# A change to a kernel

A Trainium2 kernel in raw Bass. Each change is traced through the code before it is run; then its result is given, and at the end why.

## The inputs

The reference program's inputs, by name, type and shape:

~~~text
x: float32 [32, 64, 512]
ctx_768: float32 [32, 512, 384]
mask_BxS2_bf1: bool [32, 512]
L0_xattn_Wq: float32 [512, 512]
L0_xattn_Wk: float32 [384, 512]
L0_xattn_Wv: float32 [384, 512]
L0_xattn_Wo: float32 [512, 512]
L0_attn_wq: float32 [512, 512]
L0_attn_wk: float32 [512, 512]
L0_attn_wv: float32 [512, 512]
L0_attn_wo: float32 [512, 512]
L0_ffn_w_router: float32 [512]
L0_ffn_W1: float32 [512, 2048]
L0_ffn_b1: float32 [2048]
L0_ffn_W2: float32 [2048, 512]
L0_ffn_b2: float32 [512]
~~~

## The kernel

This version passes the check below. Parts that the changes do not touch are left out, as marked.

~~~python
from contextlib import ExitStack
import numpy as np
import concourse.bass as bass
from concourse import mybir
F32 = mybir.dt.float32
F32R = mybir.dt.float32r
U8 = mybir.dt.uint8
ALU = mybir.AluOpType
ACT = mybir.ActivationFunctionType
AX_X = mybir.AxisListType.X
P = 128
HEADS = 16
# ... lines 13 to 24 left out
def perceiver_layer(nc, x, ctxT, mask, wq, wk, wv, wo, aq, ak, av, ao, router, w1, b1, w2, b2,
                    cos_tab, sin_tab, causal, same_in, before_in, slot_in, out):
    B, SQ, D = x.shape
    _, C, SK = ctxT.shape
    HD = D // HEADS
    DT, CT, KT = D // P, C // P, SK // P
    G = B * SQ // P
    BPG = P // SQ
    CH = 4
    NCH = G // CH
    PAIRS = HEADS // 2
    SCALE = float(HD) ** -0.5
# ... lines 37 to 39 left out
    with stack:
        def sem(name):
            return stack.enter_context(nc.semaphore(name))
        s_stood = sem("stood")
        def settle(eng):
            eng.sem_inc(s_stood, 1)
        psum = stack.enter_context(nc.psum_tensor("psum", [P, 8, 512], F32))
        bank = [psum[:, i, :] for i in range(8)]
        def at_least(eng, sem, value):
            if not isinstance(value, int) or value > 0:
                eng.wait_ge(sem, value)
        always = Map(nc, nc.sbuf_base)
        tok = always("tok", [P, G, D], F32)
# ... lines 53 to 58 left out
        mv3, rs3 = always("mv3", [P, G, 2], F32), always("rs3", [P, G], F32)
        base = always.at
        m = Map(nc, base)
        wk_h, wk_l = m("wk_h", [P, CT, D], F32R), m("wk_l", [P, CT, D], F32R)
        wv_h, wv_l = m("wv_h", [P, CT, D], F32R), m("wv_l", [P, CT, D], F32R)
        wo_at = m.at
        wo_h, wo_l = m("wo_h", [P, DT, D], F32R), m("wo_l", [P, DT, D], F32R)
        after_xw = m.at
        wq_r = m("wq_r", [P, DT, D], F32)
        wq_h, wq_l = m("wq_h", [P, DT, D], F32R), m("wq_l", [P, DT, D], F32R)
        wk_r, wv_r = m("wk_r", [P, CT, D], F32), m("wv_r", [P, CT, D], F32)
        wo_r = m("wo_r", [P, DT, D], F32)
        xn = m("xn", [P, CH, D], F32)
        xnT_h, xnT_l = m("xnT_h", [P, DT, CH * P], F32R), m("xnT_l", [P, DT, CH * P], F32R)
        end1 = m.at
        s_w = [sem(f"p1_wq{k}") for k in range(DT)]
        s_wkv = [sem(f"p1_w{i}") for i in range(3)]
        s_x0 = [sem(f"p1_x0_{t}") for t in range(CH)]
        s_x = [sem(f"p1_x{i}") for i in range(NCH)]
        s_id = sem("p1_id")
        s_eps = sem("p1_eps")
        s_st, s_var, s_sd, s_rs, s_xn = sem("p1_st"), sem("p1_var"), sem("p1_sd"), sem("p1_rs"), sem("p1_xn")
        s_tr, s_hi, s_lo, s_q, s_qe = sem("p1_tr"), sem("p1_hi"), sem("p1_lo"), sem("p1_q"), sem("p1_qe")
        s_wh, s_wl = sem("p1_wh"), sem("p1_wl")
        s_pw = sem("p1_pw")
# ... lines 84 to 92 stand in the diff
        rsum, rinv = m("rsum", [P, 4], F32), m("rinv", [P, 4], F32)
        assert m.at >= end1, (m.at, end1)
        qz_h, qz_l = m("qz_h", [P, 2, DT, 2, SQ], F32R), m("qz_l", [P, 2, DT, 2, SQ], F32R)
        mask8 = m("mask8", [P, BPG, SK], U8)
        mbias = m("mbias", [P, BPG, SK], F32)
        ctx_at = m.at
        ctx_r = m("ctx_r", [P, CT, SK], F32)
# ... lines 100 to 105 stand in the diff
        s_xr = sem("p2_xres")
        s_z = sem("p2_zero")
        s_cx = sem("p2_cx")
        s_qz = sem("p2_qz")
        s_qd = [sem(f"p2_qd{i}") for i in range(2)]
        s_kk = [sem(f"p2_kk{i}") for i in range(2)]
        s_mb = sem("p2_mb")
# ... lines 113 to 145 stand in the diff
                pe.wait_ge(s_cx, g * (2 * BPG) + 2 * b + 2)
            if not (first and k < 2):
                pe.wait_ge(s_KVl, g * SPT + k - 1)
            for c in range(CT):
                if KV_ORDER[k % TILES][0] == "K":
                    parts = ((wk_h, ctx_h), (wk_l, ctx_h), (wk_h, ctx_l))
                    ops = [(w[:, c, t * P:(t + 1) * P], y[:, b % 2, c, :]) for w, y in parts]
                else:
                    parts = ((ctx_h, wv_h), (ctx_h, wv_l), (ctx_l, wv_h))
                    ops = [(y[:, b % 2, c, t * P:(t + 1) * P], w[:, c, :]) for y, w in parts]
                for i, (stat, mov) in enumerate(ops):
                    ins = pe.matmul(kv_bank(k)[:], stat, mov, start=(c == 0 and i == 0),
                                    stop=(c == CT - 1 and i == PRODUCTS - 1))
            ins.then_inc(s_KV, 1)
        def pe_slot(pe, g, j, first=False, last=False, tail=False):
            s = g * SPT + j
            b, p = j // PAIRS, j % PAIRS
            if not tail:
                if p % 4 == 0:
                    pe.wait_ge(s_qz, g * (BPG * 16) + b * 16 + (p // 4 + 1) * 8)
                    pe.wait_ge(s_qd[p // 4], (g * BPG + b) * 32 + 32)
                if p % 2 == 0:
                    pe.wait_ge(s_kk[p // 2 % 2], moved(g, b * TILES + p) + 64)
                if not (first and j < 2):
                    pe.wait_ge(s_mx, s - 1)
                for q in (qz_h, qz_l):
                    ins = pe.matmul(S_bank[j % 2][:], q[:, p % 2, p // 2, :, :].rearrange("p a b -> p (a b)"),
                                    KK[:, p, :], start=(q is qz_h), stop=(q is qz_l))
# ... lines 174 to 181 stand in the diff
                        ins = pe.matmul(Wo_bank[:], o[:, n, :, :].rearrange("p a b -> p (a b)"), w[:, n, :],
                                        start=(n == 0 and i == 0), stop=(n == DT - 1 and i == PRODUCTS - 1))
                ins.then_inc(s_Wo, 1)
            if not (first and j == 0) and not (tail and j > 0):
                pe.wait_ge(s_pn, s)
                if not (first and j <= 2):
                    pe.wait_ge(s_Tl, s - 2)
                for kt in range(KT):
# ... lines 190 to 243 stand in the diff
            dve.bn_stats(st1[:], tok[:, bass.ds(g - 1, 1), :].rearrange("p a n -> p (a n)")).then_inc(s3_st, 1)
            dve.wait_ge(s3_st, g)
            settle(dve)
            dve.bn_aggr(mv1[:, 0, :], st1[:]).then_inc(s3_ag, 1)
            dve.wait_ge(s3_ag, g)
            dve.tensor_reduce(mv3[:, bass.ds(g - 1, 1), :].rearrange("p a n -> p (a n)"),
                              mv1[:].rearrange("p a n -> p n a"), AX_X, ALU.max).then_inc(s3_mv, 1)
        def layer_norm(dve, t):
            at_least(dve, s3_xn, t)
            dve.tensor_copy(cur[:, 0:2], mv3[:, bass.ds(t, 1), :].rearrange("p a b -> p (a b)"))
            dve.tensor_copy(cur[:, 2:3], rs3[:, bass.ds(t, 1)]).then_inc(s3_cu, 1)
            dve.wait_ge(s3_cu, t + 1)
            dve.tensor_scalar(xn3[:], tok[:, bass.ds(t, 1), :].rearrange("p a n -> p (a n)"), cur[:, 0:1],
                              cur[:, 2:3], ALU.subtract, ALU.mult).then_inc(s3_xn, 1)
        def dve_slot(dve, g, j, first=False, last=False, tail=False):
            s = g * SPT + j
            c = slice(j % 4, j % 4 + 1)
            if not tail:
                dve.wait_ge(s_S, s + 1)
                if not (first and j < 2):
                    dve.wait_ge(s_T, s - 1)
                if j % PAIRS == 0:
                    dve.wait_ge(s_mb, g * BPG + j // PAIRS + 1)
                settle(dve)
                dve.tensor_tensor_reduce(prob[:, j % 2, :], S_bank[j % 2][:], mbias[:, j // PAIRS, :], 1.0,
# ... lines 269 to 296 stand in the diff
            n = g * BPG + b
            if not (first and b == 0):
                sp.wait_ge(s_cx, n * 2)
            settle(sp)
            sp.dma_start(ctx_r[:], ctxT[bass.ds(n, 1), :, :].rearrange("a (t p) n -> p (a t) n", p=P))\
                .then_inc(s_raw, 16)
            if not first:
                sp.wait_ge(s_mb, n - 1)
            settle(sp)
            sp.dma_start(mask8[:, b % BPG, :], mask[bass.ds(n, 1), :].broadcast_to([P, SK])).then_inc(s_mraw[b % BPG], 16)
        def sp_keys(sp, g, k):
            sp.wait_ge(s_KVl, g * SPT + k + 1)
            t = KV_ORDER[k % TILES][1]
            settle(sp)
            for rows, part, place in ((UPPER, k_hi, KK[UPPER, 2 * t, :]), (LOWER, k_hi, KK[LOWER, 2 * t + 1, :]),
                                      (UPPER, k_lo, KK[LOWER, 2 * t, :]), (LOWER, k_lo, KK[UPPER, 2 * t + 1, :])):
                sp.dma_start(place.bitcast(F32), part[rows, t % 2, :].bitcast(F32)).then_inc(s_kk[t % 2], 16)
        def sp_queries(sp, g, b, half):
            sp.wait_ge(s_qz, (g * BPG + b) * 16 + half * 8 + 4)
            t = slice(2 * half, 2 * half + 2)
            settle(sp)
            for pl, rows, other in ((0, UPPER, LOWER), (1, LOWER, UPPER)):
                sp.dma_start(qz_h[other, pl, t, :, :].rearrange("p a b c -> p (a b c)").bitcast(F32),
                             qz_h[rows, pl, t, :, :].rearrange("p a b c -> p (a b c)").bitcast(F32))\
                    .then_inc(s_qd[half], 16)
        def sp_tile(sp, g, first, last):
            if not last:
# ... lines 324 to 330 left out
            if not first:
                sp.wait_ge(s_x1, g + 1)
            settle(sp)
            sp.dma_start(xres[:], xt[:, bass.ds(g, 1), :]).then_inc(s_xr, 16)
            if not last:
# ... lines 336 to 338 left out
            if not last:
# ... lines 340 to 343 left out
        def pool_ctx(pool, g, b, first):
            n = g * BPG + b
            pool.wait_ge(s_raw, n * 16 + 16)
            if not (first and b == 0):
                pool.wait_ge(s_qz, (n - 1) * 16 + 8)
            if not (first and b < 2):
                pool.wait_ge(s_KV, (n - 1) * TILES)
            settle(pool)
            pool.tensor_scalar(ctx_h[:, b % 2, :, :], ctx_r[:], 1.0, None, ALU.mult).then_inc(s_cx, 1)
            pool.wait_ge(s_cx, n * 2 + 1)
            settle(pool)
            pool.tensor_tensor(ctx_l[:, b % 2, :, :], ctx_r[:], ctx_h[:, b % 2, :, :].bitcast(F32),
                               ALU.subtract).then_inc(s_cx, 1)
        def pool_q(pool, g, b, half, first, last):
            n = g * BPG + b
            if not (first and b == 0):
                pool.wait_ge(s_S, n * PAIRS - 4 + 4 * half)
            qt = tok[:, bass.ds(g, 1), :].rearrange("p a (n b q) -> p (a n) b q", n=DT, b=BPG)
            t = slice(2 * half, 2 * half + 2)
            for low in (0, 1):
                for r in range(4):
                    rows = slice(r * HD, (r + 1) * HD)
                    src, dst = qt[rows, t, b, :], qz_h[rows, r // 2, t, r % 2, :]
                    if low or r:
                        pool.wait_ge(s_qz, n * 16 + half * 8 + 4 * low + r)
                    elif half == 0:
                        pool.wait_ge(s_mb, n + 1)
                    elif not last or b < BPG - 1:
                        pool.wait_ge(s_cx, n * 2 + 4)
                    settle(pool)
                    if low:
                        ins = pool.tensor_tensor(qz_l[rows, r // 2, t, r % 2, :], src, dst.bitcast(F32), ALU.subtract)
                    else:
                        ins = pool.tensor_copy(dst, src)
                    ins.then_inc(s_qz, 1)
        def pool_mask(pool, g, b, first):
            n = g * BPG + b
            pool.wait_ge(s_mraw[b], g * 16 + 16)
            if not first:
                pool.wait_ge(s_mx, (n - 1) * PAIRS)
            if not (first and b == 0):
# ... lines 385 to 398 stand in the diff
                tile(g, False, False)
            tile(G - 1, False, True)
        m = Map(nc, base)
        raw3 = m("raw3", [P, 3, DT, D], F32)
        assert m.at <= wo_at
        m = Map(nc, ctx_at)
        qw_h, qw_l = m("aq_h", [P, DT, D], F32R), m("aq_l", [P, DT, D], F32R)
        kw_h = m("ak_h", [P, DT, D], F32R)
        rope = m("rope", [P, 2, HD], F32)
        cmask = m("cmask", [P, SQ], F32)
        assert m.at <= ctx_end
        s3_w = [sem(f"p3_w{i}") for i in range(4)]
# ... lines 411 to 414 left out
        xn_at = PT_end - 4 * (D + 16)
        m = Map(nc, xn_at)
        cur = m("cur", [P, 3], F32)
        xn3 = m("xn3", [P, D], F32)
        xn_end = m.at
        assert m.at <= PT_end
        with nc.Block() as block:
            @block.sync
            def _(sp):
                for t in range(CH):
                    sp.dma_start(tok[:, t, :], xt[:, t, :]).then_inc(s_x0[t], 16)
                for c in range(1, NCH):
                    sp.dma_start(tok[:, c * CH:(c + 1) * CH, :], xt[:, c * CH:(c + 1) * CH, :]).then_inc(s_x[c], 16)
                for i, (r, w) in enumerate(((wk_r, wk), (wv_r, wv), (wo_r, wo))):
# ... lines 429 to 433 left out
            def _(pool):
# ... lines 435 to 441 left out
                def split(i, r, h, l):
# ... lines 443 to 445 left out
                    pool.tensor_tensor(l[:], r[:], h[:].bitcast(F32), ALU.subtract).then_inc(s_pw, 1)
# ... lines 447 to 457 left out
            def _(dve):
                def deviations(c):
                    for t in range(CH):
                        dve.wait_ge(s_x[c] if c else s_x0[t], 16)
                        dve.bn_stats(stats[:, t, :], tok[:, c * CH + t, :]).then_inc(s_st, 1)
# ... lines 463 to 470 left out
                def normalize(c):
                    if c >= 1:
                        dve.wait_ge(s_tr, DT * c)
                    for t in range(CH):
                        dve.tensor_scalar(xn[:, t, :], tok[:, c * CH + t, :], mv[:, t, 0:1], rstd[:, t:t + 1],
                                          ALU.subtract, ALU.mult).then_inc(s_xn, 1)
                def low(c, k):
                    dve.wait_ge(s_hi, DT * c + k + 1)
                    dve.tensor_tensor(xnT_l[:, k, :], bank[k][:], xnT_h[:, k, :].bitcast(F32),
                                      ALU.subtract).then_inc(s_lo, 1)
                deviations(0)
                normalize(0)
                for k in range(DT):
                    dve.wait_ge(s_wh, k + 1)
                    dve.tensor_tensor(wq_l[:, k, :], wq_r[:, k, :], wq_h[:, k, :].bitcast(F32),
                                      ALU.subtract).then_inc(s_wl, 1)
                    low(0, k)
                deviations(1)
                normalize(1)
                for c in range(1, NCH):
                    low(c, 0)
                    low(c, 1)
# ... lines 493 to 495 left out
                    low(c, 2)
                    low(c, 3)
            @block.scalar
            def _(act):
# ... lines 500 to 502 left out
                def deviation(c):
                    act.wait_ge(s_var, CH * (c + 1))
                    act.activation(rstd[:], mv[:, :, 1], ACT.Sqrt, bias=epsb[:]).then_inc(s_sd, 1)
                def high(c, k):
# ... lines 507 to 509 left out
                    act.activation(xnT_h[:, k, :], bank[k][:], ACT.Copy).then_inc(s_hi, 1)
                deviation(0)
                for k in range(DT):
                    act.wait_ge(s_w[k], 16)
                    act.activation(wq_h[:, k, :], wq_r[:, k, :], ACT.Copy).then_inc(s_wh, 1)
# ... lines 515 to 517 left out
                for c in range(NCH):
# ... lines 519 to 524 left out
                    for mt in range(DT):
                        act.activation(
                            tok[:, c * CH:(c + 1) * CH, mt * P:(mt + 1) * P],
                            bank[4 + mt][:].rearrange("p (t n) -> p t n", t=CH), ACT.Copy).then_inc(s_qe, 1)
# ... lines 529 to 533 left out
            def _(pe):
                def transpose(c, k):
# ... lines 536 to 538 left out
                    for t in range(CH):
                        ins = pe.transpose(bank[k][:, t * P:(t + 1) * P], xn[:, t, k * P:(k + 1) * P], ident[:])
# ... lines 541 to 544 left out
                for c in range(NCH):
                    for k in range(DT):
# ... lines 547 to 549 left out
                        for mt in range(DT):
                            if c >= 1 and k == 0:
                                pe.wait_ge(s_qe, DT * (c - 1) + mt + 1)
                            for w, y in ((wq_h, xnT_h), (wq_h, xnT_l), (wq_l, xnT_h)):
                                ins = pe.matmul(bank[4 + mt][:], w[:, k, mt * P:(mt + 1) * P], y[:, k, :],
# ... lines 555 to 564 left out
        with nc.Block() as block:
            @block.sync
            def _(sp):
                for k in range(0, AHEAD, 2):
                    sp_keys(sp, 0, k)
                tiles(sp, lambda g, first, last: sp_tile(sp, g, first, last))
                sp.wait_ge(s_KV, B * TILES)
                for i, w in enumerate((aq, ak, av)):
                    sp.dma_start(raw3[:, i], w.rearrange("(t p) n -> p t n", p=P)).then_inc(s3_w[i], 16)
                for i in range(BPG):
                    rows = slice(i * SQ, (i + 1) * SQ)
                    sp.dma_start(rope[rows, 0, :], cos_tab).then_inc(s3_c, 16)
                    sp.dma_start(rope[rows, 1, :], sin_tab).then_inc(s3_c, 16)
                    sp.dma_start(cmask[rows, :], causal).then_inc(s3_c, 16)
# ... lines 579 to 584 stand in the diff
                pool.tensor_scalar(qw_h[:], raw3[:, 0], 1.0, None, ALU.mult).then_inc(s3_ws, 1)
                pool.wait_ge(s3_ws, 1)
                pool.tensor_tensor(qw_l[:], raw3[:, 0], qw_h[:].bitcast(F32), ALU.subtract).then_inc(s3_ws, 1)
                pool.wait_ge(s3_w[1], 16)
                pool.wait_ge(s3_ws, 2)
                pool.tensor_scalar(kw_h[:], raw3[:, 1], 1.0, None, ALU.mult).then_inc(s3_ws, 1)
            @block.tensor
            def _(pe):
                def tile(g, first, last):
                    for j in range(SPT):
                        pe_slot(pe, g, j, first, last)
# ... lines 596 to 602 stand in the diff
                def tile(g, first, last):
                    for j in range(SPT):
                        act_slot(act, g, j, first, last)
# ... lines 606 to 612 stand in the diff
            @block.vector
            def _(dve):
                def tile(g, first, last):
                    for j in range(SPT):
                        dve_slot(dve, g, j, first, last)
                dve.sem_inc(s_x1, 1)
# ... lines 619 to 630 stand in the diff
        FF = w1.shape[0]
        ST = B * KEEP // P
        m = Map(nc, ctx_end)
        b1_sb, b2_sb = m("b1_sb", [P, FF], F32), m("b2_sb", [P, D], F32)
        router_sb = m("router_sb", [P, D], F32)
        ones = m("ones", [P, P], F32)
        same, before = m("same", [P, P], F32), m("before", [P, P], F32)
        slot_no = m("slot_no", [P, 2, P], F32)
        assert m.at <= nc.sbuf_usable_end, m.at
        s4_c, s4_on = sem("p4_const"), sem("p4_ones")
        nmr = m("nmr", [P, G], F32)
# ... lines 642 to 644 left out
        kw_l = m("ak_l", [P, DT, D], F32R)
        vw_h, vw_l = m("av_h", [P, DT, D], F32R), m("av_l", [P, DT, D], F32R)
        ow_r = m("ao_r", [P, DT, D], F32)
        ow_h, ow_l = m("ao_h", [P, DT, D], F32R), m("ao_l", [P, DT, D], F32R)
        qb = m("qb", [P, DT, BPG, 4, SQ], F32)
        pb_h = m("pb_h", [P, DT, BPG, 2, P], F32R)
        sm = m("sm", [P, 2, DT, 2, BPG, SQ], F32)
# ... lines 652 to 655 left out
        v_h = m("v_h", [P, 2, D], F32R)
        r_cos, r_sin = m("r_cos", [P, D], F32), m("r_sin", [P, D], F32)
        q_r, k_r = m("q_r", [P, D], F32), m("k_r", [P, D], F32)
        mx3, rc3 = m("mx3", [P, HEADS], F32), m("rc3", [P, 2, HEADS], F32)
        o_h, o_l = m("o_h", [P, DT, BPG, SQ], F32R), m("o_l", [P, DT, BPG, SQ], F32R)
        assert m.at <= ctx_at, (m.at, ctx_at)
        m = Map(nc, base)
        pb_l, v_l = m("pb_l", [P, DT, BPG, 2, P], F32R), m("v_l", [P, 2, D], F32R)
# ... lines 664 to 675 left out
        def has(t):
            return not isinstance(t, int) or 0 <= t < G
        def one_tile(t):
            return tok[:, bass.ds(t, 1), :].rearrange("p a n -> p (a n)")
        def project(pe, b, y_h, y_l, w_h, w_l):
            for k in range(DT):
                for i, (y, w) in enumerate(((y_h, w_h), (y_h, w_l), (y_l, w_h))):
                    ins = pe.matmul(b, y[:, k, :], w[:, k, :], start=(k == 0 and i == 0),
                                    stop=(k == DT - 1 and i == PRODUCTS - 1))
            return ins
        def pe3(pe, t, par):
            nxt = 1 - par
            if has(t):
                pe.wait_ge(s3_aq, t + 1)
                at_least(pe, s3_xl, t + 2 if not isinstance(t, int) else min(t + 2, G))
                for n in range(DT):
                    ins = pe.transpose(bank[0][:, n * P:(n + 1) * P], q_r[:, n * P:(n + 1) * P], ident[:])
                ins.then_inc(s3_Tq, 1)
                pe.wait_ge(s3_ak, t + 1)
                for n in range(DT):
                    ins = pe.transpose(bank[1][:, n * P:(n + 1) * P], k_r[:, n * P:(n + 1) * P], ident[:])
                ins.then_inc(s3_Tk, 1)
            if has(t + 1):
                at_least(pe, s3_xl, t + 2)
                at_least(pe, s3_v, t + 1)
                if isinstance(t, int) and t == -1:
                    pe.wait_ge(s3_ws, 2)
                project(pe, bank[2], x3_h[:, nxt, :, :], x3_l[:, nxt, :, :], qw_h, qw_l).then_inc(s3_Q, 1)
            if has(t):
                pe.wait_ge(s3_kT, t + 1)
                pe.wait_ge(s3_qa, 4 * t + 4)
                for n in range(DT):
# ... lines 708 to 711 left out
                    for b in range(BPG):
                        for pl in range(2):
                            at = pl * 2 * P + b * SQ
                            ins = pe.matmul(bank[4 + n % 2][:, at:at + P],
# ... lines 716 to 718 left out
            if has(t + 1):
                at_least(pe, s3_x, t - 1)
                if isinstance(t, int) and t == -1:
                    pe.wait_ge(s3_ws, 3)
                    pe.wait_ge(s3_wd, 1)
                project(pe, bank[3], x3_h[:, nxt, :, :], x3_l[:, nxt, :, :], kw_h, kw_l).then_inc(s3_K, 1)
            if has(t - 1):
                pe.wait_ge(s3_pn, t)
                for h in range(2):
                    for i in range(4):
                        n, pl = 2 * h + i // 2, i % 2
                        ins = pe.transpose(bank[h][:, i * P:(i + 1) * P],
                                           sm[:, nxt, n, pl, :, :].rearrange("p b k -> p (b k)"), ident[:])
                    ins.then_inc(s3_PT, 1)
            if has(t + 1):
                pe.wait_ge(s3_rq, 2 * t + 4)
                if isinstance(t, int) and t == -1:
                    pe.wait_ge(s3_wa, 1)
                    pe.wait_ge(s3_wd, 2)
                project(pe, bank[2], x3_h[:, nxt, :, :], x3_l[:, nxt, :, :], vw_h, vw_l).then_inc(s3_V, 1)
            if has(t - 1):
                pe.wait_ge(s3_v, t)
                for n in range(DT):
# ... lines 742 to 747 left out
                    for i, (v, p) in enumerate(((v_h, pb_h), (v_l, pb_h), (v_h, pb_l))):
                        ins = pe.matmul(bank[(6, 7, 4, 5)[n]], v[:, nxt, n * P:(n + 1) * P],
# ... lines 750 to 782 left out
        def p_block(h, b):
            rows, heads = slice(b * SQ, (b + 1) * SQ), slice(2 * h, 2 * h + 2)
            return (bank[h][rows, :].rearrange("p (n l c) -> p n l c", n=2, l=2),
                    pb_h[rows, heads, b, :, :], pb_l[rows, heads, b, :, :])
        def act3(act, t, par):
            nxt = 1 - par
            copy = lambda o, i: act.activation(o, i, ACT.Copy)
            if has(t):
# ... lines 791 to 795 left out
                copy(k_T[:].rearrange("p n c -> p (n c)"), bank[1]).then_inc(s3_kT, 1)
# ... lines 797 to 803 left out
            if has(t):
                act.wait_ge(s3_su, t + 1)
                s_ = sm[:, par].rearrange("p a b c d -> p (a b c d)")
                act.activation(s_, s_, ACT.Exp).then_inc(s3_ex, 1)
# ... lines 808 to 814 left out
            if has(t + 2):
                act.wait_ge(s3_XT, t + 3)
                at_least(act, s3_V, t + 1)
                copy(x3_h[:, par].rearrange("p n c -> p (n c)"), bank[0]).then_inc(s3_xh, 1)
            if has(t + 1):
# ... lines 820 to 824 left out
                copy(v_h[:, nxt, :], bank[2]).then_inc(s3_vh, 1)
        def rotate_parts(dve, psum_bank, done, pool_sem, pool_count):
            at_least(dve, pool_sem, pool_count)
            p4 = psum_bank.rearrange("p (h i) -> p h i", h=HEADS)
            dve.tensor_tensor(r_cos[:].rearrange("p (h i) -> p h i", h=HEADS), p4,
                              rope[:, 0:1, :].broadcast_to([P, HEADS, HD]), ALU.mult).then_inc(done, 1)
# ... lines 831 to 836 left out
        def next_stats(dve, t):
# ... lines 838 to 844 left out
            dve.tensor_copy(mv3[:, bass.ds(t, 1), :], mv1[:]).then_inc(s4_mv, 1)
        def act_deviations(act, tiles):
            act.wait_ge(s4_mv, tiles.stop)
            act.activation(rs3[:, tiles], mv3[:, tiles, 1], ACT.Sqrt, bias=epsb[:]).then_inc(s4_sd, 1)
# ... lines 849 to 855 left out
        def dve3(dve, t, par):
# ... lines 857 to 862 left out
            if has(t):
                at_least(dve, s3_PT, 2 * t - 2)
                for n in range(DT):
                    dve.wait_ge(s3_S, 4 * t + n + 1)
                    src = bank[4 + n % 2].rearrange("p (u w) -> p u w", w=P)[:, :, 0:SQ]
                    dve.scalar_tensor_tensor(out=sm[:, par, n].rearrange("p l b k -> p (l b) k"), in0=src,
                                             scalar=SCALE, in1=cmask[:].rearrange("p (a k) -> p a k", a=1)
                                             .broadcast_to([P, 4, SQ]), op0=ALU.mult, op1=ALU.add).then_inc(s3_ms, 1)
# ... lines 871 to 881 left out
            if has(t - 1):
                at_least(dve, s3_PV, 2 * t - 2)
                for h in range(2):
                    for b in range(BPG):
                        src, high, low = p_block(h, b)
                        dve.wait_ge(s3_pa, 4 * (t - 1) + 2 * h + b + 1)
                        dve.tensor_tensor(low, src, high.bitcast(F32), ALU.subtract).then_inc(s3_pd, 1)
            if has(t - 1):
                at_least(dve, s3_Wo, t - 1)
                for pair in range(2):
                    for r in range(4):
                        src, high, low = o_block(pair, r)
                        dve.wait_ge(s3_oa, 8 * (t - 1) + 4 * pair + r + 1)
                        dve.tensor_tensor(low, src, high.bitcast(F32), ALU.subtract).then_inc(s3_od, 1)
            if has(t + 2):
                dve.wait_ge(s3_xh, t + 3)
                dve.tensor_tensor(x3_l[:, par].rearrange("p n c -> p (n c)"), bank[0],
                                  x3_h[:, par].rearrange("p n c -> p (n c)").bitcast(F32),
                                  ALU.subtract).then_inc(s3_xl, 1)
            if has(t + 1):
                dve.wait_ge(s3_vh, t + 2)
                dve.tensor_tensor(v_l[:, nxt, :], bank[2], v_h[:, nxt, :].bitcast(F32), ALU.subtract).then_inc(s3_v, 1)
            if has(t):
                dve.wait_ge(s3_ex, t + 1)
                dve.tensor_reduce(rc3[:, 0, :], sm[:, par].rearrange("p n l b k -> p (n l b) k"), AX_X,
                                  ALU.add).then_inc(s3_sm, 1)
# ... lines 908 to 910 left out
            if isinstance(t, int) and t == 0:
                dve.wait_ge(s3_z, 3)
                dve.wait_ge(s3_wa, 2)
                dve.tensor_tensor(ow_l[:], ow_r[:], ow_h[:].bitcast(F32), ALU.subtract).then_inc(s3_wd, 1)
            if isinstance(t, int) and t == G:
                dve_deviations(dve, MOST, 0)
            if has(t - 1):
                dve.wait_ge(s3_Wo, t)
                dve.tensor_tensor(one_tile(t - 1), bank[3], one_tile(t - 1), ALU.add).then_inc(s3_x, 1)
        def pool3(pool, t, par):
            if has(t + 1):
# ... lines 922 to 924 left out
                pool.tensor_tensor(q_r[:], r_cos[:], r_sin[:], ALU.add).then_inc(s3_aq, 1)
            if has(t):
# ... lines 927 to 929 left out
                pool.tensor_tensor(s_, s_, mx3[:].rearrange("p (u a) -> p u a", a=1).broadcast_to([P, HEADS, SQ]),
                                   ALU.subtract).then_inc(s3_su, 1)
            if has(t + 1):
# ... lines 933 to 935 left out
                pool.tensor_tensor(k_r[:], r_cos[:], r_sin[:], ALU.add).then_inc(s3_ak, 1)
            if has(t):
# ... lines 938 to 940 left out
                pool.tensor_tensor(s_, s_, rc3[:, 1, :].rearrange("p (u a) -> p u a", a=1)
                                   .broadcast_to([P, HEADS, SQ]), ALU.mult).then_inc(s3_pn, 1)
# ... lines 943 to 950 left out
        with nc.Block() as block:
            @block.sync
            def _(sp):
# ... lines 954 to 960 left out
                sp.dma_start(b2_sb[:], b2.rearrange("(a n) -> a n", a=1).broadcast_to([P, D])).then_inc(s4_c, 16)
# ... lines 962 to 970 left out
            def _(dve):
                def low(weights, h, l):
                    dve.tensor_tensor(l[:], raw3[:, weights], h[:].bitcast(F32), ALU.subtract).then_inc(s3_wd, 1)
# ... lines 974 to 976 left out
                dve.reciprocal(rs3[:, G - 1:G], rs3[:, G - 1:G]).then_inc(s3_rs, 1)
# ... lines 978 to 982 left out
                dve.wait_ge(s3_c, 16 * 3 * BPG)
                steps(dve, dve3, -1)
            @block.scalar
            def _(act):
                act3(act, -2, 0)
                act.wait_ge(s3_w[2], 16)
                act.activation(vw_h[:], raw3[:, 2], ACT.Copy).then_inc(s3_wa, 1)
                act.wait_ge(s3_mv, G)
                act.activation(rs3[:, G - 1:G], mv3[:, G - 1, 1:2], ACT.Sqrt, bias=epsb[:]).then_inc(s3_sd, 1)
# ... lines 992 to 1027 left out
        def load(sp, f, n, e):
            at_least(sp, s5_wl, n - DEEP + 1)
            settle(sp)
            sp.dma_start(w_r[:, e, 0, :], w1[bass.ds(f, 1), :, :].rearrange("a p n -> p (a n)")).then_inc(s5_w[e], 16)
            sp.dma_start(w_r[:, e, 1, :], w2[bass.ds(f, 1), :, :].rearrange("a p n -> p (a n)")).then_inc(s5_w[e], 16)
        def split_high(act, n, e):
            act.wait_ge(s5_w[e], 32 * (n // DEEP + 1) if isinstance(n, int) else (n - e) * (32 // DEEP) + 32)
            at_least(act, s5_Y, n - DEEP + 1)
            act.activation(w_h[:, e], w_r[:, e], ACT.Copy).then_inc(s5_wh, 1)
        def split_low(pool, n, e):
            pool.wait_ge(s5_wh, n + 1)
            settle(pool)
            pool.tensor_tensor(w_l[:, e], w_r[:, e], w_h[:, e].bitcast(F32), ALU.subtract).then_inc(s5_wl, 1)
# ... lines 1041 to 1053 left out
        with nc.Block() as block:
            @block.sync
            def _(sp):
                for f in range(DEEP):
                    load(sp, f, f, f)
                def store(q):
                    if q == 0:
                        return
                    for t in range(G):
                        sp.wait_ge(s5_x, t + 1)
                        sp.dma_start(outt[:, t, :], tok[:, t, :]).then_inc(s5_out, 16)
                    sp.wait_ge(s5_out, 16 * G)
                ffn_tiles(sp, lambda f, n, e, q: None if isinstance(n, int) and n < DEEP else load(sp, f, n, e), store)
            @block.gpsimd
            def _(pool):
                def add(c):
                    pool.wait_ge(s4_xn, CH * c + CH)
                    t = tok[:, c * CH:(c + 1) * CH, :]
                    pool.tensor_tensor(t, t, xn4[:, c % XN], ALU.add).then_inc(s4_tk, 1)
# ... lines 1073 to 1078 left out
            def _(dve):
                def scores(c):
                    for t in range(CH):
                        dve.wait_ge(s4_xn, CH * c + t + 1)
                        n = CH * c + t
                        dve.tensor_tensor_reduce(dots[:, t, :], xn4[:, c % XN, t, :], router_sb[:], 1.0, 0.0,
                                                 ALU.mult, ALU.add, s_all[:, n:n + 1]).then_inc(s4_s, 1)
# ... lines 1086 to 1091 left out
                def compare(c):
                    dve.wait_ge(s4_R, c + 1)
                    for t in range(CH):
                        row, own = bank4(c, 0)[:, t * P:(t + 1) * P], s_all[:, c * CH + t:c * CH + t + 1]
                        dve.scalar_tensor_tensor(out=junk[:, 2 * t, :], in0=row, scalar=own, in1=same[:],
                                                 op0=ALU.is_gt, op1=ALU.mult, accum_out=r1[:, t:t + 1]).then_inc(s4_eq, 1)
                        dve.scalar_tensor_tensor(out=junk[:, 2 * t + 1, :], in0=row, scalar=own, in1=before[:],
                                                 op0=ALU.is_equal, op1=ALU.mult, accum_out=r2[:, t:t + 1]).then_inc(s4_eq, 1)
                def one_hot(c):
                    dve.wait_ge(s4_eq, 2 * CH * (c + 1))
                    dve.tensor_tensor(rank[:], r1[:], r2[:], ALU.add).then_inc(s4_rk, 1)
# ... lines 1103 to 1108 left out
                def low(c, h):
                    dve.wait_ge(s4_gh, 2 * c + h + 1)
                    at = slice((2 * c + h) * P, (2 * c + h + 1) * P)
                    dve.tensor_tensor(xs_l[:, :, at], bank4(c, 1 + h).rearrange("p (k n) -> p k n", k=DT),
                                      xs_h[:, :, at].bitcast(F32), ALU.subtract).then_inc(s4_gl, 1)
# ... lines 1114 to 1131 left out
                def split(f, n, e, q):
# ... lines 1133 to 1137 left out
                    dve.tensor_tensor(hid_l[:, e, :], hid[:, e, :], hid_h[:, e, :].bitcast(F32),
                                      ALU.subtract).then_inc(s5_gl, 1)
                    if isinstance(n, int) and n in between:
                        between[n]()
                def update(q):
                    dve.wait_ge(s5_Y, FF * (q + 1))
                    at_least(dve, s5_Sc, TPC * q)
                    for i in range(4):
                        dve.tensor_tensor(y_sb[:, i, :], y_bank[i], b2_sb[:], ALU.add).then_inc(s5_y, 1)
# ... lines 1147 to 1149 left out
                    for t in range(TPC * q, TPC * (q + 1)):
                        dve.wait_ge(s5_Sc, t + 1)
                        dve.scalar_tensor_tensor(out=tok[:, t, :], in0=sc_bank[t % 2], scalar=w_all[:, t:t + 1],
                                                 in1=tok[:, t, :], op0=ALU.mult, op1=ALU.add).then_inc(s5_x, 1)
                ffn_tiles(dve, split, update)
            @block.scalar
            def _(act):
                def normalize(c):
# ... lines 1158 to 1161 left out
                    for t in range(CH):
                        n = CH * c + t
                        act.activation(xn4[:, c % XN, t, :], tok[:, n, :], ACT.Identity, bias=nmr[:, n:n + 1],
                                       scale=rs3[:, n:n + 1]).then_inc(s4_xn, 1)
                def high(c, h):
                    act.wait_ge(s4_G, 2 * c + h + 1)
                    at = slice((2 * c + h) * P, (2 * c + h + 1) * P)
                    act.activation(xs_h[:, :, at], bank4(c, 1 + h).rearrange("p (k n) -> p k n", k=DT),
                                   ACT.Copy).then_inc(s4_gh, 1)
                def one_hots(c):
                    act.wait_ge(s4_T, c + 1)
                    act.activation(ohT[:, c * CH:(c + 1) * CH, :], bank4(c, 3).rearrange("p (k n) -> p k n", k=CH),
                                   ACT.Copy).then_inc(s4_oc, 1)
# ... lines 1175 to 1187 left out
                def weights():
                    act.wait_ge(s4_s, G)
# ... lines 1190 to 1192 left out
                def gelu(f, n, e, q):
# ... lines 1194 to 1197 left out
                    act.activation(hid[:, e % 2, :], h_bank[e % 2], ACT.Gelu_apprx_tanh,
                                   bias=b1_sb[:, bass.ds(f, 1)]).then_inc(s5_g, 1)
# ... lines 1200 to 1203 left out
            def _(pe):
# ... lines 1205 to 1238 left out
                def hidden(n, e, q):
                    pe.wait_ge(s5_wl, n + 1)
                    at_least(pe, s5_g, n - 1)
                    for k in range(DT):
                        cols = slice(q * 4 * P, (q + 1) * 4 * P)
# ... lines 1244 to 1282 left out
def constants(queries, hd, theta=10000.0):
# ... lines 1284 to 1324 left out
~~~

## The check

Each version is built for the chip and then run in the instruction-level simulator with its race detector on. The run must end, and the outputs must be finite and agree with the reference within bounds. A version can fail by a data race, a semaphore race, a deadlock, NaN or inf, wrong values, a read of memory that it has not written, or a refusal by the build. The simulator fills memory that was never written with NaN and refuses most reads of bytes that still belong to an earlier tile.

## Change 1, to the kernel above

~~~diff
--- before.py
+++ after.py
@@ -84,9 +84,9 @@
         m = Map(nc, after_xw)
         xres = m("xres", [P, 1, D], F32)
         KK = m("KK", [P, PAIRS, SK], F32R)
-        V_h, V_l = m("V_h", [P, 2, KT, D], F32R), m("V_l", [P, 2, KT, D], F32R)
+        V_hl = m("V_hl", [P, 2, KT, PAIRS, 2, 2 * HD], F32R)
         prob = m("prob", [P, 2, SK], F32)
-        PT_h, PT_l = m("PT_h", [P, 2, KT, 2, P], F32R), m("PT_l", [P, 2, KT, 2, P], F32R)
+        PT = m("PT", [P, 4, KT, 2, P], F32R)
         PT_end = m.at
         OT_h, OT_l = m("OT_h", [P, DT, BPG, SQ], F32R), m("OT_l", [P, DT, BPG, SQ], F32R)
         mx, nmx = m("mx", [P, 4], F32), m("nmx", [P, 4], F32)
@@ -100,6 +100,7 @@
         ctx_h, ctx_l = m("ctx_h", [P, 2, CT, SK], F32R), m("ctx_l", [P, 2, CT, SK], F32R)
         ctx_end = m.at
         k_hi, k_lo = m("k_hi", [P, 2, SK], F32R), m("k_lo", [P, 2, SK], F32R)
+        o_main, o_sum = m("o_main", [P // 2, 2, P], F32), m("o_sum", [P, 2, 2, SQ], F32)
         assert m.at <= nc.sbuf_usable_end, m.at
         s_raw = sem("p2_ctx")
         s_mraw = [sem(f"p2_mask{i}") for i in range(BPG)]
@@ -113,33 +114,35 @@
         s_S, s_KV, s_T, s_PV, s_Wo = sem("p2_S"), sem("p2_KV"), sem("p2_T"), sem("p2_PV"), sem("p2_Wo")
         s_mx, s_nm, s_ex, s_ri, s_pn = sem("p2_mx"), sem("p2_nm"), sem("p2_ex"), sem("p2_ri"), sem("p2_pn")
         s_Th, s_Tl, s_KVh, s_KVl = sem("p2_Th"), sem("p2_Tl"), sem("p2_KVh"), sem("p2_KVl")
-        s_Oh, s_Ol = sem("p2_Oh"), sem("p2_Ol")
+        s_Oa, s_Of, s_Oh, s_Ol = sem("p2_Oa"), sem("p2_Of"), sem("p2_Oh"), sem("p2_Ol")
         s_x1 = sem("p2_x1")
-        S_bank, KV_bank, T_bank, PV_bank, Wo_bank = bank[0:2], bank[2:4], bank[4:6], bank[6], bank[7]
+        S_bank, KV_bank, T_bank, PV_bank, Wo_bank = bank[0:2], bank[2:4], bank[4:6], bank[6:8], bank[6]
         SPT = BPG * PAIRS
         AHEAD = 6
         TILES = KT + DT
         KV_ORDER = [(kind, t) for t in range(DT) for kind in "KV"]
-        GROUPS = BPG * DT
         UPPER, LOWER = slice(0, P // 2), slice(P // 2, P)
         PRODUCTS = 3
-        def group(j, lag):
-            n = (j - lag) // 2
-            return n, n % DT, (n % GROUPS) // DT
+        QUADS = SPT // 2
+        def quad(m):
+            return m % DT, m % QUADS // DT
         def kv_bank(k):
             return KV_bank[k % 2]
         def high_part(k):
             kind, t = KV_ORDER[k % TILES]
-            return V_h[:, (k // TILES) % 2, t, :] if kind == "V" else k_hi[:, t % 2, :]
+            return V_hl[:, (k // TILES) % 2, t, :, 0, :] if kind == "V" else k_hi[:, t % 2, :]
         def low_part(k):
             kind, t = KV_ORDER[k % TILES]
-            return V_l[:, (k // TILES) % 2, t, :] if kind == "V" else k_lo[:, t % 2, :]
+            return V_hl[:, (k // TILES) % 2, t, :, 1, :] if kind == "V" else k_lo[:, t % 2, :]
+        def kv_source(k):
+            b = kv_bank(k)
+            return b.rearrange("p (a n) -> p a n", a=PAIRS) if KV_ORDER[k % TILES][0] == "V" else b
         def moved(g, k):
             return (g * BPG + k // TILES) * (64 * DT // 2) + k % TILES // 4 * 64
         def pt_half(j, low):
-            return (PT_l if low else PT_h)[:, (j // 2) % 2, :, j % 2, :]
-        def heads_of(psum, r):
-            return psum[r * HD:(r + 1) * HD, :].rearrange("p (n h q) -> p n h q", n=2, h=4)[:, :, r, :]
+            return PT[:, j % 4, :, 1 if low else 0, :]
+        def pv_part(m, rows):
+            return PV_bank[m % 2][rows, :].rearrange("p (a l n) -> p a l n", a=2, l=2)
         def pe_kv(pe, g, k, first):
             b, t = k // TILES, KV_ORDER[k % TILES][1]
             if k % TILES == 0:
@@ -174,8 +177,9 @@
                 ins.then_inc(s_S, 1)
                 if not (last and j + AHEAD >= SPT):
                     pe_kv(pe, g, j + AHEAD, first)
-            if j == 3 and not first:
-                pe.wait_ge(s_Ol, g * (2 * GROUPS))
+            if j == 6 and not first:
+                pe.wait_ge(s_Ol, g * DT)
+                pe.wait_ge(s_Of, g * (4 * QUADS) + (0 if tail else 4))
                 pe.wait_ge(s_x1, g)
                 for n in range(DT):
                     for i, (o, w) in enumerate(((OT_h, wo_h), (OT_l, wo_h), (OT_h, wo_l))):
@@ -190,54 +194,56 @@
                     ins = pe.transpose(T_bank[(j - 1) % 2][:, kt * P:(kt + 1) * P],
                                        prob[:, (j - 1) % 2, kt * P:(kt + 1) * P], ident[:])
                 ins.then_inc(s_T, 1)
-            if j % 2 == 1 and not (first and j == 1) and not (tail and j > 1):
-                n, quarter, odd = group(j, 3)
-                pe.wait_ge(s_Tl, s - 1)
-                if j % PAIRS == 3:
-                    pe.wait_ge(s_KVl, g * SPT + (j // PAIRS + 1) * TILES)
-                if n % 2 == 0 and not (first and n == 0):
-                    pe.wait_ge(s_Ol, g * (2 * GROUPS) + 2 * n)
-                half = n % 2 * 2 * P
+            if not (first and j < 3) and not (tail and j > 2):
+                x = j - 3
+                m = x // 2
+                pe.wait_ge(s_Tl, s - 2)
+                if x % PAIRS == 0:
+                    pe.wait_ge(s_KVl, g * SPT + x + TILES)
+                if x % 2 == 0 and not (first and m < 2):
+                    pe.wait_ge(s_Of, g * (4 * QUADS) + 4 * (m - 1))
+                if x == 4 and not first:
+                    pe.wait_ge(s_x1, g + 1)
+                half = slice(x % 2 * 2 * P, (x % 2 + 1) * 2 * P)
                 for kt in range(KT):
-                    for i, (v, t) in enumerate(((V_h, PT_h), (V_h, PT_l), (V_l, PT_h))):
-                        ins = pe.matmul(PV_bank[:, half:half + 2 * P], v[:, odd, kt, quarter * P:(quarter + 1) * P],
-                                        t[:, n % 2, kt, :, :].rearrange("p a b -> p (a b)"),
-                                        start=(kt == 0 and i == 0), stop=(kt == KT - 1 and i == PRODUCTS - 1))
+                    ins = pe.matmul(PV_bank[m % 2][:, half],
+                                    V_hl[:, x % SPT // PAIRS, kt, x % PAIRS, :, :].rearrange("p a b -> p (a b)"),
+                                    PT[:, x % 4, kt, :, :].rearrange("p a b -> p (a b)"),
+                                    start=(kt == 0), stop=(kt == KT - 1))
                 ins.then_inc(s_PV, 1)
         def act_kv(act, g, k):
             act.wait_ge(s_KV, g * SPT + k + 1)
             if KV_ORDER[k % TILES][0] == "K" and not (isinstance(g, int) and g == 0 and k < 4):
                 act.wait_ge(s_kk[k // 2 % 2], moved(g, k))
-            act.activation(high_part(k), kv_bank(k), ACT.Copy).then_inc(s_KVh, 1)
+            act.activation(high_part(k), kv_source(k), ACT.Copy).then_inc(s_KVh, 1)
         def dve_kv(dve, g, k):
             dve.wait_ge(s_KVh, g * SPT + k + 1)
-            dve.tensor_tensor(low_part(k), kv_bank(k), high_part(k).bitcast(F32), ALU.subtract).then_inc(s_KVl, 1)
+            dve.tensor_tensor(low_part(k), kv_source(k), high_part(k).bitcast(F32), ALU.subtract).then_inc(s_KVl, 1)
         def act_slot(act, g, j, first=False, last=False, tail=False):
             s = g * SPT + j
+            c = slice(j % 4, j % 4 + 1)
             if not (first and j < 2) and not (tail and j > 1):
                 act.wait_ge(s_T, s - 1)
                 if not (first and j < 6):
-                    act.wait_ge(s_PV, g * GROUPS + (j - 2) // 2 - 1)
+                    act.wait_ge(s_PV, s - 5)
                 act.activation(pt_half(j - 2, False), T_bank[j % 2].rearrange("p (k n) -> p k n", k=KT),
                                ACT.Copy).then_inc(s_Th, 1)
+            if not tail:
+                act.wait_ge(s_nm, s + 1)
+                act.activation(prob[:, j % 2, :], prob[:, j % 2, :], ACT.Exp, bias=nmx[:, c], scale=SCALE,
+                               accum_out=rsum[:, c]).then_inc(s_ex, 1)
             if not tail and not (last and j - 1 + AHEAD >= SPT) and not (first and j == 0):
                 act_kv(act, g, j - 1 + AHEAD)
-            if j % 4 == 2 and not (first and j == 2):
-                n, quarter, odd = group(j, 4)
-                act.wait_ge(s_PV, g * GROUPS + n + 1)
-                if n == 1 and not first:
+            if j % 4 == 0 and not (first and j < 8):
+                m = (j - 6) // 2
+                n, odd = quad(m)
+                act.wait_ge(s_Of, g * (4 * QUADS) + 4 * m + 4)
+                if m == 1 and not first:
                     act.wait_ge(s_Wo, g)
-                for r in range(4):
-                    act.activation(OT_h[r * HD:(r + 1) * HD, quarter - 1:quarter + 1, odd, :], heads_of(PV_bank, r),
-                                   ACT.Copy).then_inc(s_Oh, 1)
-            if tail:
-                return
-            c = slice(j % 4, j % 4 + 1)
-            act.wait_ge(s_nm, s + 1)
-            act.activation(prob[:, j % 2, :], prob[:, j % 2, :], ACT.Exp, bias=nmx[:, c], scale=SCALE,
-                           accum_out=rsum[:, c]).then_inc(s_ex, 1)
-            act.wait_ge(s_ri, s + 1)
-            act.activation(prob[:, j % 2, :], prob[:, j % 2, :], ACT.Copy, scale=rinv[:, c]).then_inc(s_pn, 1)
+                act.activation(OT_h[:, n - 1:n + 1, odd, :], o_sum[:, m // 2 % 2, :, :], ACT.Copy).then_inc(s_Oh, 1)
+            if not tail:
+                act.wait_ge(s_ri, s + 1)
+                act.activation(prob[:, j % 2, :], prob[:, j % 2, :], ACT.Copy, scale=rinv[:, c]).then_inc(s_pn, 1)
         def dve_stats(dve, g):
             dve.wait_ge(s_x1, g + 1)
             settle(dve)
@@ -269,28 +275,41 @@
                                          -3.0e38, ALU.add, ALU.max, mx[:, c]).then_inc(s_mx, 1)
                 dve.wait_ge(s_mx, s + 1)
                 dve.tensor_scalar(nmx[:, c], mx[:, c], -SCALE, None, ALU.mult).then_inc(s_nm, 1)
+            if j == 7 and not first:
+                dve.wait_ge(s_Wo, g)
+                dve.wait_ge(s_xr, g * 16)
+                dve.tensor_tensor(tok[:, bass.ds(g - 1, 1), :], Wo_bank[:].rearrange("p (a n) -> p a n", a=1),
+                                  xres[:], ALU.add).then_inc(s_x1, 1)
+            m = (j - 5) // 2
+            outputs = j % 2 == 1 and not (first and j < 5) and not (tail and j > 3)
+            quads = g * QUADS + m
+            if outputs:
+                dve.wait_ge(s_PV, g * SPT + 2 * m + 2)
+                if not (first and m == 0):
+                    dve.wait_ge(s_Of, g * (4 * QUADS) + 4 * m)
+                dve.tensor_reduce(o_main[:], pv_part(m, UPPER).rearrange("p a l n -> p a n l"), AX_X,
+                                  ALU.add).then_inc(s_Oa, 1)
             if not (first and j < 2) and not (tail and j > 1):
                 dve.wait_ge(s_Th, s - 1)
                 dve.tensor_tensor(pt_half(j - 2, True), T_bank[j % 2].rearrange("p (k n) -> p k n", k=KT),
                                   pt_half(j - 2, False).bitcast(F32), ALU.subtract).then_inc(s_Tl, 1)
-            if not tail and not (last and j - 1 + AHEAD >= SPT) and not (first and j == 0):
-                dve_kv(dve, g, j - 1 + AHEAD)
-            if j % 4 == 2 and not (first and j == 2):
-                n, quarter, odd = group(j, 4)
-                dve.wait_ge(s_Oh, g * (2 * GROUPS) + 2 * n + 2)
-                for r in range(4):
-                    rows, two = slice(r * HD, (r + 1) * HD), slice(quarter - 1, quarter + 1)
-                    dve.tensor_tensor(OT_l[rows, two, odd, :], heads_of(PV_bank, r),
-                                      OT_h[rows, two, odd, :].bitcast(F32), ALU.subtract).then_inc(s_Ol, 1)
-            if j == 5 and not first:
-                dve.wait_ge(s_Wo, g)
-                dve.wait_ge(s_xr, g * 16)
-                dve.tensor_tensor(tok[:, bass.ds(g - 1, 1), :], Wo_bank[:].rearrange("p (a n) -> p a n", a=1),
-                                  xres[:], ALU.add).then_inc(s_x1, 1)
+            if outputs:
+                dve.wait_ge(s_Oa, quads + 1)
+                if m % 2 == 0 and not (first and m < 4):
+                    dve.wait_ge(s_Ol, (g * QUADS + m) // 2 - 1 if isinstance(g, int) else g * DT + (m // 2 - 1))
+                for a in range(2):
+                    for h in range(2):
+                        rows, cols = slice(h * HD, (h + 1) * HD), slice(h * SQ, (h + 1) * SQ)
+                        low = slice(P // 2 + h * HD, P // 2 + (h + 1) * HD)
+                        place = slice(a * 2 * HD + h * HD, a * 2 * HD + (h + 1) * HD)
+                        dve.tensor_tensor(o_sum[place, m // 2 % 2, m % 2, :], pv_part(m, low)[:, a, 0, cols],
+                                          o_main[rows, a, cols], ALU.add).then_inc(s_Of, 1)
             if tail:
                 return
             dve.wait_ge(s_ex, s + 1)
             dve.reciprocal(rinv[:, c], rsum[:, c]).then_inc(s_ri, 1)
+            if not (last and j - 1 + AHEAD >= SPT) and not (first and j == 0):
+                dve_kv(dve, g, j - 1 + AHEAD)
             if j == 11 and not first:
                 dve_stats(dve, g)
         def sp_context(sp, g, b, first):
@@ -385,14 +404,26 @@
                 pool.wait_ge(s_qz, n * 16)
             settle(pool)
             pool.tensor_scalar(mbias[:, b, :], mask8[:, b, :], -1.0, BIG, ALU.add, ALU.mult).then_inc(s_mb, 1)
+        def pool_outputs(pool, g, i, queries):
+            n, odd = quad(2 * i + 1)
+            pool.wait_ge(s_Oh, g * DT + i + 1)
+            pool.wait_ge(s_qz, queries)
+            settle(pool)
+            pool.tensor_tensor(OT_l[:, n - 1:n + 1, odd, :], o_sum[:, i % 2, :, :],
+                               OT_h[:, n - 1:n + 1, odd, :].bitcast(F32), ALU.subtract).then_inc(s_Ol, 1)
+            pool.wait_ge(s_Ol, g * DT + i + 1)
         def pool_tile(pool, g, first=False, last=False):
             for b in range(BPG):
                 if not (first and b == 0):
                     pool_mask(pool, g, b, first)
                     pool_q(pool, g, b, 0, first, last)
+                if not first:
+                    pool_outputs(pool, g, b * 2 - 3, (g * BPG + b) * 16 + 8)
                 if not (last and b == BPG - 1):
                     pool_ctx(pool, g, b + 1, first)
                 pool_q(pool, g, b, 1, first, last)
+                if not (first and b == 0):
+                    pool_outputs(pool, g, b * 2 - 2, (g * BPG + b) * 16 + 16)
         def tiles(eng, tile):
             tile(0, True, False)
             with eng.Fori(1, G - 1) as g:
@@ -579,6 +610,8 @@
             @block.gpsimd
             def _(pool):
                 tiles(pool, lambda g, first, last: pool_tile(pool, g, first, last))
+                for i in range(-3, 0):
+                    pool_outputs(pool, G, i, B * 16)
                 pool.wait_ge(s_KV, B * TILES)
                 pool.wait_ge(s_qz, B * 16)
                 pool.wait_ge(s3_w[0], 16)
@@ -596,7 +629,7 @@
                 for k in range(2, AHEAD):
                     pe_kv(pe, 0, k, True)
                 tiles(pe, tile)
-                for j in range(4):
+                for j in (0, 1, 2, 6):
                     pe_slot(pe, G, j, tail=True)
             @block.scalar
             def _(act):
@@ -606,7 +639,7 @@
                 for k in range(AHEAD):
                     act_kv(act, 0, k)
                 tiles(act, tile)
-                for j in range(4):
+                for j in (0, 1, 4):
                     act_slot(act, G, j, tail=True)
                 act.wait_ge(s3_mv, G - 1)
                 act.activation(rs3[:, 0:G - 1], mv3[:, 0:G - 1, 1], ACT.Sqrt, bias=epsb[:]).then_inc(s3_sd, 1)
@@ -619,12 +652,12 @@
                 for k in range(AHEAD):
                     dve_kv(dve, 0, k)
                 tiles(dve, tile)
-                for j in range(6):
-                    if j == 5:
+                for j in (0, 1, 2, 3, 7):
+                    if j == 7:
                         dve.wait_ge(s3_sd, 1)
                         dve.reciprocal(rs3[:, 0:G - 1], rs3[:, 0:G - 1]).then_inc(s3_rs, 1)
                         dve.wait_ge(s3_rs, 1)
-                        dve.wait_ge(s_PV, G * GROUPS)
+                        dve.wait_ge(s_PV, G * SPT)
                         layer_norm(dve, 0)
                     dve_slot(dve, G, j, tail=True)
         KEEP = SQ // 2
~~~

### Trace

1. The diff, in order.
 - V_h/V_l become V_hl; PT_h/PT_l become PT with 4 slots.
 - o_main and o_sum are added after k_lo.
 - s_Oa and s_Of are added. PV takes banks 6 and 7, and Wo shares bank 6. quad, kv_source and pv_part replace the old helpers.
 - PE: Wo moves to j==6; one PV group runs per slot x=j-3.
 - ACT: PT waits on s_PV s-5; exp moves before act_kv; OT_h is copied from o_sum at j%4==0.
 - DVE: the Wo add moves to j==7; o_main and o_sum are computed; dve_kv moves last.
 - Pool: pool_outputs writes OT_l.
 - Tails become PE (0,1,2,6), ACT (0,1,4), DVE (0,1,2,3,7), plus three pool_outputs.

2. Shapes. `heads_of` splits 512 columns as n=2, h=4, q, so SQ=64, BPG=2, SPT=16. HD=32 makes D=512, DT=4, PAIRS=8; KT=4 follows from `T_bank`. V_hl is 2·4·8·2·64=8192 floats per partition, as V_h plus V_l were. PT is 4·4·2·128=4096, equal to the old two. So PT_end is unchanged. The growth is o_main 1 KiB and o_sum 1 KiB past ctx_end. The total depends on left-out allocations and cannot be formed; the growth is small.

3. Does the new product give the same result? The stationary operand is 128 columns, V high 64 then V low 64. The moving operand is PT high 128 then low 128. Rows 0-63 hold Vh·Ph (l=0) and Vh·Pl (l=1); rows 64-127 hold Vl·Ph at l=0. `tensor_reduce` over l sums the first two, and `pv_part(m, low)[:, a, 0, cols]` adds the third. These are the three old products. Head h takes rows h·32 and columns h·64. `place` = a·64+h·32 is its feature row in quarter m%4, since pairs 2m and 2m+1 make that quarter. kv_source splits V's 512 columns as 8×64, matching `V_hl[:, b, t, :, 0, :]`. Values agree.

4. Operand rules. Each o_sum add has in0 in PSUM at partition 64 or 96, in1 in SBUF at 0 or 32, and output at a third quadrant. The Trainium skill's VectorE page ties the quadrant hang, and the compiler's refusal, to two SBUF inputs; here there is one, and only one PSUM tensor. Pool's inputs are o_sum and OT_h, both SBUF. Legal.

5. Is bank 6 or 7 overwritten too early? Quad m starts at even x with `s_Of, g*32 + 4*(m-1)`: quad m-2 is finished. For x=-2, m=-1: g·32-8, correct. Wo at j=6 waits g·32+4, quad 0 of bank 6 read; quad 1 (x=2,3) is in bank 7. x=4 at j=7 returns to bank 6 and waits `s_x1, g+1`, which the DVE's j==7 add raises (initial 1, then one per tile). DVE reads quad m at slot 2m+5 only after s_PV 2m+2, both halves. The second half's start clears written-bits, not the first half's data, and that half has already stopped accumulating. Bank use closes.

6. Is V_hl overwritten while read? k=17 replaces batch 0's V at ACT j=12. That slot's s_PV wait is 16g+7, which covers only x≤6; x=7 remains. But act_kv waits s_KV g·16+18, raised by PE slot 11's KV matmul, and x=7 was issued in slot 10. The skill's TensorE page states that matmuls complete in program order, so x=7 has finished. k=25 runs at j=4 of the next tile, from PE slot 3, after x=-1 in slot 2. Closed.

7. PT: ACT slot j writes slot (j-2)%4, last used by x=j-6; s_PV s-5 counts it. PE's x=j-3 waits s_Tl s-2, which counts slot j-3. DVE's low half follows s_Th. The layer_norm scratch at PT's end waits for s_PV G·16, the total of one per slot.

8. o_main and o_sum. The next o_main reduce waits s_Of 4·quads; the adds wait s_Oa quads+1. o_sum slot (m//2)%2 was last used by pair i-2; the wait is s_Ol g·4+i-1, which is its count, and Pool's increment follows s_Oh, covering ACT's read too. In tile 0, m=0 and m=2 are fresh slots; m=4 waits 1. The integer form gives the same number.

9. OT. ACT at j=0,4,8,12 has m=-3,-1,1,3 and quads n=1,3,1,3, odd=1,1,0,0. Pool's i=-3..0 gives m=-5,-3,-1,1 with i%2 matching the o_sum slot. m==1 waits s_Wo g, so OT_h is free; Pool's OT_l write follows through s_Oh. Wo waits s_Ol 4g. Closed for data.

10. Can this deadlock? In tile g, Pool's i=-3 needs ACT j=12 of tile g-1; i=-2 needs ACT j=0; i=-1 needs ACT j=4, whose quad DVE finishes at j=3. Wo at PE j=6 needs i=-1; Pool's preceding pool_q(g,1,0) needs S only through slot 3. i=0 needs ACT j=8, while PE j=12 needs queries that Pool produces before it. DVE j=1,5,9,13 need i=-3,-2,-1,0: all available. pool_ctx(g,1), needed at PE j=2, follows i=-3 only.

11. Slot order among engines. PE's pe_kv at j needs s_KVl from the end of DVE slot j-1, which needs ACT's exp at j-1 and act_kv from PE slot j-2. No term needs PE slot j. ACT's OT copy needs s_Of from DVE j-1. No cycle.

12. SP waits `s_x1, g + 1`, now raised at DVE j=7 instead of j=5. PE slot 6 needs the k=6 keys first. Whether that sp_keys precedes the wait lies in left-out lines 324 to 330; no printed line shows otherwise, so nothing is concluded from it.

13. Tails. PE (0,1,2) give x=-3,-2,-1; j=6 does Wo with s_Of 32G, all quads. ACT j=0,4 copy the last two pairs; DVE j=1,3 produce m=-2,-1 and j=7 adds Wo. Pool's three calls bring s_Ol to 4G, and PE's s_x1 G is met by 1 plus G-1 adds. Counts balance.

14. Weighing: the riskiest access is the V_hl overwrite at k=17, closed by `act.wait_ge(s_KV, g * SPT + k + 1)` with in-order matmuls. What remains is the SBUF total and SP's unseen order. No printed line yields a fault, so a pass is forecast.

Verdict before the run: it passes the check (chance of passing: 75 in 100).

### Result

The version passed the check. It also gave the right result on a Trainium2 chip.

## Why change 1 passed

A near version failed with a data race:

~~~text
RaceCondition: Single-core race (core 0)
WRITE(o_main_94) without proper synchronization with prior op READ(o_main_94) which is DVE instruction #2300, but this WRITE is only synchronized with DVE instructions through #2299.
Prior Instruction I-4505 : DVE TensorTensor wait:S[p2_Ol]>=62 out=[dt.float32@o_sum_95_set+128:[[256, 32], [1, 64]]] in=[dt.float32@psum_set+265216:[[4096, 32], [1, 64]], dt.float32@o_main_94_set:[[256, 32], [1, 64]]] op=AluOpType.add  update:S[p2_Of]++1
[cut]
~~~

From that version to this one:

~~~diff
--- before.py
+++ after.py
@@ -286,4 +286,6 @@
             if outputs:
                 dve.wait_ge(s_PV, g * SPT + 2 * m + 2)
+                if not (first and m == 0):
+                    dve.wait_ge(s_Of, g * (4 * QUADS) + 4 * m)
                 dve.tensor_reduce(o_main[:], pv_part(m, UPPER).rearrange("p a l n -> p a n l"), AX_X,
                                   ALU.add).then_inc(s_Oa, 1)
~~~

The tightest new storage is `o_main`: one buffer, written once per quad by `dve.tensor_reduce(o_main[:], ...)` and read by four adds that each raise `s_Of`. The next reduce on the same engine overwrites it. In the tail, at the reduce of m=-1, the wait just above it, `s_PV, g * SPT + 2 * m + 2`, tells of DVE's adds only through PE's own waits: PE's `s_Of` wait reaches `4 * (m - 1)`, which covers quad m-2, not quad m-1, and its `s_Tl` wait counts a subtract that DVE issues before the adds of quad m-1. What keeps it right is `dve.wait_ge(s_Of, g * (4 * QUADS) + 4 * m)`, the count of every add up to quad m-1.

The near version lacks exactly that wait. Its message names a WRITE of `o_main_94` not ordered after a READ by the add that waits `S[p2_Ol]>=62`. In the printed formulas 62 with an even m fits only g=16, m=-2: the psum offset is partition 64, bank 6, and o_sum+128 is its slot. That is likely the tail, with the reduce of m=-1 as the writer. There DVE slot 2 issues nothing, so only the `s_PV` wait stands between. In full slots the later waits on DVE's own `s_mx` come in between.

The rule, from the message and the Trainium skill's VectorE page: program order on DVE does not order a write after a read; a wait or an explicit drain must. The skill measures read-after-write only; the write-after-read case is the message's.

The trace in hindsight. Step 8 decided it for the lines at issue: "The next o_main reduce waits s_Of 4·quads", which is the wait the near version lacks. Step 14 named the V_hl overwrite as the riskiest access instead.

Step 4 is false: "output at a third quadrant". `place` starts at 0 or 32 for a=0, the quadrant of `o_main[rows, a, cols]`, and at 64 or 96 for a=1, the quadrant of `pv_part(m, low)`.

Step 12 rested on left-out lines about SP's order, and step 2 left the SBUF total open; the pass settles both.

To carry over. When a change adds a single-buffered scratch that one engine both writes and reads back, check that each rewrite comes after a wait that covers the last reader, or after an explicit drain, above all in the drain trips where the usual in-between waits are skipped.
